# A change to a kernel

A Trainium2 kernel in raw Bass. Each change is traced through the code before it is run; then its result is given, and at the end why.

## The inputs

The reference program's inputs, by name, type and shape:

~~~text
x: float32 [16, 64, 128, 128]
L0_conv_bias: float32 [1, 64, 1, 1]
L0_conv_up_filter: float32 [12, 12]
L0_conv_dn_filter: float32 [12, 12]
L1_conv_ln1_w: float32 [1, 64, 1, 1]
L1_conv_ln1_b: float32 [1, 64, 1, 1]
L1_conv_pw1_w: float32 [128, 64]
L1_conv_pw1_b: float32 [128]
L1_conv_dw_w: float32 [128, 1, 3, 3]
L1_conv_dw_b: float32 [128]
L1_conv_sca_w: float32 [64, 64]
L1_conv_sca_b: float32 [64]
L1_conv_pw2_w: float32 [64, 64]
L1_conv_pw2_b: float32 [64]
L1_conv_ln2_w: float32 [1, 64, 1, 1]
L1_conv_ln2_b: float32 [1, 64, 1, 1]
L1_conv_pw3_w: float32 [128, 64]
L1_conv_pw3_b: float32 [128]
L1_conv_pw4_w: float32 [64, 64]
L1_conv_pw4_b: float32 [64]
L1_conv_beta1: float32 [1, 64, 1, 1]
L1_conv_beta2: float32 [1, 64, 1, 1]
~~~

## The kernel

This version passes the check below. Parts that the changes do not touch are left out, as marked.

~~~python
from contextlib import ExitStack
import concourse.bass as bass
from concourse import mybir
F32 = mybir.dt.float32
F32R = mybir.dt.float32r
BF16 = mybir.dt.bfloat16
I32 = mybir.dt.int32
ALU = mybir.AluOpType
ACT = mybir.ActivationFunctionType
AX = mybir.AxisListType
P = 128
UP = 2 * P
TAPS = 12
PAD_LO = (TAPS - 1) // 2
PAIRS = TAPS + 1
CENTRE = TAPS // 2 - 1
SLOPE = 0.2
GAIN = float(2.0 ** 0.5)
RANK1_TOL = 2.0 ** -21
LN_EPS = 1e-6
def build(nc, x, bias, up_filter, dn_filter, ln1_w, ln1_b, pw1_w, pw1_b, dw_w, dw_b, sca_w, sca_b,
          pw2_w, pw2_b, ln2_w, ln2_b, pw3_w, pw3_b, pw4_w, pw4_b, beta1, beta2, out):
    B, C, H, W = x.shape
    assert (C, H, W) == (64, P, P) and tuple(up_filter.shape) == (TAPS, TAPS)
    IMGS = B * C
    STEPS = IMGS // 2
    HW = H * W
    HALF = HW // 2
    CHUNK_ROWS = 16
    CHUNKS = H // CHUNK_ROWS
    BLOCK_ROWS = 4
    BLOCKS = CHUNK_ROWS // BLOCK_ROWS
    N = BLOCK_ROWS * W
    TAIL = HALF // N
    l0_out = nc.dram_tensor("l0_out", [IMGS, H, W], F32, kind="Internal").ap()
# ... lines 36 to 39 left out
    with ExitStack() as ctx:
        def sb(name, shape, dt=F32):
            return ctx.enter_context(nc.sbuf_tensor(name, shape, dt))
        def sem(name):
            return ctx.enter_context(nc.semaphore(name))
        bank = [ctx.enter_context(nc.psum_tensor(f"bank{i}", [P, 512], F32)) for i in range(8)]
# ... lines 46 to 48 left out
        def prep_only(pattern, **dims):
            n = 1
            for d in dims.values():
                n *= d
            taken[0] += n
            assert taken[0] <= stage_home.shape[-1]
            return stage_home[:, taken[0] - n:taken[0]].rearrange(pattern, **dims)
# ... lines 56 to 63 left out
        BAND = 2 * UP
        tap_of = sb("tap_of", [P, BAND], I32)
        res = sb("res", [P, HALF])
        gate = sb("gate", [P, HALF])
        split = sb("split", [P, 2, CHUNK_ROWS + 2, W + 2], F32R)
        paired = sb("paired", [P, 2, CHUNK_ROWS + 2, W + 2], F32R)
        masked = gate[:, 0:PAIRS * BAND].rearrange("p (t o) -> p t o", t=PAIRS)
        t_out = sb("t_out", [P, 2, 2, N])
        part = sb("part", [P, 4, 2, N], F32R)
        col_pair = sb("col_pair", [P, 2, CHUNK_ROWS, W], F32R)
        band = t_out[:, :, :, :].rearrange("p a b n -> p (a b n)")[:, 0:2 * BAND].rearrange(
            "p (a o) -> p a o", a=2)
        band_hi, band_lo = (part[:, s, :, :].rearrange("p h n -> p (h n)").rearrange("p (a o) -> p a o", a=2)
                            for s in range(2))
        used = {}
        def work(home, pattern, **dims):
            n = 1
            for d in dims.values():
                n *= d
            at = used.get(id(home), 0)
            used[id(home)] = at + n
            assert at + n <= home.shape[-1]
            return home[:, at:at + n].rearrange(pattern, **dims)
# ... lines 87 to 101 left out
        PADW = W + 6
# ... lines 103 to 111 left out
        w_hi = sb("w_hi", [P, 9, P], F32R)
        w_lo_pair = sb("w_lo_pair", [P, 3, P], F32R)
        w_lo_col = sb("w_lo_col", [P, P], F32R)
        w_lo_last = sb("w_lo_last", [P, P], F32R)
# ... lines 116 to 118 left out
        ident = prep_only("p (a b) -> p (a b)", a=1, b=P)
        swap = sb("swap", [P, P])
        diag_of = sb("diag_of", [P, P], I32)
        part_of = sb("part_of", [P, P], I32)
        w_nat = prep_only("p (n a c) -> p n a c", n=5, a=2, c=C)
        dwc = sb("dwc", [P, 9])
        colsum = sb("colsum", [P, 8])
        corr_o = prep_only("p (a b) -> p (a b)", a=1, b=P)
        corr = sb("corr", [P, P])
        corr_part = sb("corr_part", [P, P], BF16)
        edge_cols = sb("edge_cols", [P, BLOCK_ROWS, 2], BF16)
        edge_top = sb("edge_top", [P, W], BF16)
        edge_bottom = sb("edge_bottom", [P, W], BF16)
        wbd2 = sb("wbd2", [P, P])
        wbd2_b = sb("wbd2_b", [P, P])
        wbd3 = sb("wbd3", [P, 2, P])
        wbd3_b = sb("wbd3_b", [P, 2, P])
        wbd4 = sb("wbd4", [P, P])
        wsca = sb("wsca", [P, P])
# ... lines 138 to 142 left out
        col_o = sb("col_o", [P, 4])
# ... lines 144 to 148 left out
        ln2ab = sb("ln2ab", [P, 2])
        bias3 = sb("bias3", [P, 2])
        gsum = sb("gsum", [P, CHUNKS * BLOCKS // 2])
        gtot = sb("gtot", [P, 1])
        attn = sb("attn", [P, 1])
        filt_landed = sem("filt_landed")
        const_landed = sem("const_landed")
        tap_index = sem("tap_index")
        dve_prep = sem("dve_prep")
        taps_ready = sem("taps_ready")
        corr_ready = sem("corr_ready")
        consts_ready = sem("consts_ready")
        bias_spread = sem("bias_spread")
        bands_ready = sem("bands_ready")
        x_landed = [sem(f"x_landed{i}") for i in range(2)]
        x_biased = sem("x_biased")
        x_hi_ready = sem("x_hi_ready")
        x_split = sem("x_split")
        s1_done = sem("s1_done")
# ... lines 168 to 182 left out
        g_zeroed = sem("g_zeroed")
        g_biased = sem("g_biased")
        g_up_done = sem("g_up_done")
        g_scaled = sem("g_scaled")
        g_z_ready = sem("g_z_ready")
        g_down_done = sem("g_down_done")
        g_y_ready = sem("g_y_ready")
        g_stored = [sem(f"g_stored{i}") for i in range(2)]
        pe_prep = sem("pe_prep")
        w1_ready = sem("w1_ready")
        res_landed = [sem(f"res_landed{i}") for i in range(4)]
        stage_landed = [sem(f"stage_landed{i}") for i in range(2)]
        pads_zeroed = sem("pads_zeroed")
        pair_top = sem("pair_top")
        pair_bottom = sem("pair_bottom")
        col_lower = sem("col_lower")
        col_upper = sem("col_upper")
        first_landed = sem("first_landed")
        chunk_landed = [sem(f"chunk_landed{i}") for i in range(2)]
# ... lines 202 to 232 left out
        u2_done = sem("u2_done")
        u1_done = sem("u1_done")
        tgate2_ready = sem("tgate2_ready")
        gate2_ready = sem("gate2_ready")
        pw4_done = sem("pw4_done")
        sum_ready = sem("sum_ready")
        outb_ready = sem("outb_ready")
        out_stored = [sem(f"out_stored{i}") for i in range(2)]
        block = ctx.enter_context(nc.Block())
        def each_step(eng, step, lags):
            def live(g):
                return [0 <= g - lag < STEPS for lag in range(lags)]
            for g in range(8):
                step(g, g // 2, g % 4, live(g))
            with eng.Fori(2, STEPS // 4) as i:
                for k in range(4):
                    step(i * 4 + k, i * 2 + k // 2, k, [True] * lags)
            for g in range(STEPS, STEPS + lags - 1):
                step(g, g // 2, g % 4, live(g))
        UNITS = IMGS // 4
        def each_unit(eng, unit, lag):
            for u in range(4):
                unit(u, u % 2, True, u >= 1)
            with eng.Fori(2, UNITS // 2) as i:
                for k in range(2):
                    unit(i * 2 + k, k, True, True)
            if lag:
                unit(UNITS, 0, False, True)
        def by_rank(eng, separable, general):
            eng.wait_ge(rank_known, 1)
            flag = eng.value_load(is_rank1[0:1, 0:1], min_val=0, max_val=1)
            with eng.If(flag > 0):
                separable()
            with eng.Else():
                general()
        def each_batch(eng, batch):
            batch(0, True, False, B > 1)
            if B > 2:
                batch(1, True, True, True)
            if B > 3:
                with eng.Fori(0, B - 3) as i:
                    batch(i + 2, True, True, True)
            if B > 1:
                batch(B - 1, True, True, False)
            batch(B, False, True, False)
        SLOTS = CHUNKS * BLOCKS
        PW2_AT = 2
        LN2_AT = PW2_AT + TAIL // 2
        FFN_AT = LN2_AT + 3
        BN1_AT = LN2_AT - 1
        LN1_AT = BN1_AT + TAIL
        SPLIT_AT = SLOTS - BLOCKS
        PIECES = ((0, 6), (6, 12), (12, CHUNK_ROWS + 2))
        PIECE_AT = ((0,), (1,), (2,), ())
        def ln2_index(b):
            return 2 * b if not (isinstance(b, int) and b == B) else 2 * B - 1
        @block.sync
        def _(sp):
# ... lines 291 to 295 left out
            def load(u, slot, wait):
                if wait:
                    sp.wait_ge(x_biased, u - 1)
                sp.dma_start(raw[:, slot, :, :], x_rows[:, bass.ds(u * 4, 4), :]).then_inc(x_landed[slot], 16)
            def store(u, slot):
                sp.wait_ge(y_ready, u * 2 + 2)
                sp.dma_start(l0_rows[:, bass.ds(u * 4, 4), :], y[:, slot, :, :]).then_inc(y_stored[slot], 16)
            def load_chunk(b, c, slot, wait=True):
                q = b * CHUNKS + c
                if wait:
# ... lines 306 to 309 left out
                    sp.wait_ge(col_upper, q - 1)
                    sp.sem_inc(sp_waited, 1)
                lo = 1 if c == 0 else 0
                n = CHUNK_ROWS + 2 - lo - (1 if c == CHUNKS - 1 else 0)
# ... lines 314 to 317 left out
            def load_first(biased_count, early):
                if early:
                    for slot in range(2):
                        sp.wait_ge(y_stored[slot], 16 * (C // 8))
                for s in range(2):
                    sp.dma_start(gate[64 * s:64 * s + 64, :], l0_half[s, 0:C, :]).then_inc(first_landed, 16)
                load_chunk(0, 0, 0, False)
                sp.wait_ge(biased_count, UNITS)
                load_chunk(0, 1, 1, False)
            def separable():
                AHEAD = 4
                for u in range(AHEAD + 2):
                    load(u, u % 2, u >= 2)
                    if u >= AHEAD:
                        store(u - AHEAD, u % 2)
                with sp.Fori(3, UNITS // 2) as i:
                    for k in range(2):
                        load(i * 2 + k, k, True)
                        store(i * 2 + k - AHEAD, k)
                load_first(x_biased, True)
                for u in range(UNITS - AHEAD, UNITS):
                    store(u, u % 2)
                for slot in range(2):
                    sp.wait_ge(y_stored[slot], 16 * (UNITS // 2))
            def general():
                def unit(u, slot, now, before):
                    if now:
                        if not (isinstance(u, int) and u < 2):
                            sp.wait_ge(g_biased, u - 1)
                        sp.dma_start(raw2[:, slot, :, :], x_rows[:, bass.ds(u * 4, 4), :]
                                     ).then_inc(g_landed[slot], 16)
                    if before:
                        sp.wait_ge(g_y_ready, u)
                        sp.dma_start(l0_rows[:, bass.ds(u * 4 - 4, 4), :], y2[:, 1 - slot, :, :]
                                     ).then_inc(g_stored[1 - slot], 16)
# ... lines 353 to 357 left out
            def load_stage(b, q):
                slot = q % 2
                sp.wait_ge(bn1_done, b * TAIL + q * 2 - 2)
                sp.sem_inc(sp_waited, 1)
                for s in range(2):
                    sp.dma_start(stage[64 * s:64 * s + 64, slot, :],
                                 l0_half[s, bass.ds(b * C, C), q * 2 * N:(q + 1) * 2 * N]
                                 ).then_inc(stage_landed[slot], 16)
            def load_res(b, q):
                if not (isinstance(b, int) and b == 0):
                    sp.wait_ge(sum_ready, b * TAIL - TAIL + q * 4 + 4)
                    sp.sem_inc(sp_waited, 1)
                for s in range(2):
                    sp.dma_start(res[64 * s:64 * s + 64, q * 4 * N:(q + 1) * 4 * N],
                                 l0_half[s, bass.ds(b * C, C), q * 4 * N:(q + 1) * 4 * N]
                                 ).then_inc(res_landed[q], 16)
            def store_out(b, q):
                slot = q % 2
                sp.wait_ge(outb_ready, b * TAIL + q * 2 + 2)
                sp.sem_inc(sp_waited, 1)
                for s in range(2):
                    sp.dma_start(out_half[s, bass.ds(b * C, C), q * 2 * N:(q + 1) * 2 * N],
                                 t_out[64 * s:64 * s + 64, slot, :, :].rearrange("p a n -> p (a n)")
                                 ).then_inc(out_stored[slot], 16)
            def batch(b, conv, tail, nxt):
                def stages(*parts):
                    for q in parts if nxt else ():
                        load_stage(b + 1, q)
                def stores(*parts):
                    for q in parts if tail else ():
                        store_out(b - 1, q)
                def residuals(*parts):
                    for q in parts if conv else ():
                        load_res(b, q)
# ... lines 392 to 423 left out
        def _(pool):
            for lo, n, base, step, per_row in ((0, UP, PAD_LO + 1, -1, 2), (UP, P, PAD_LO, -2, 1),
                                               (UP + P, P, P + PAD_LO, -2, 1)):
                pool.iota(tap_of[:, lo:lo + n], [[step, n]], base=base,
                          channel_multiplier=per_row).then_inc(tap_index, 1)
            pool.iota(diag_of[:, :], [[-1, P]], base=0, channel_multiplier=1).then_inc(tap_index, 1)
            for n, at in enumerate(range(0, P, 32)):
                pool.wait_ge(tap_index, 4 + n)
                pool.iota(part_of[at:at + 32, :], [[0, P]], base=0, channel_multiplier=1).then_inc(tap_index, 1)
            pool.wait_ge(tap_index, 8)
            pool.memset(col_pair[:, :, :, 0:1].bitcast(F32), 0.0).then_inc(tap_index, 1)
            pool.memset(corr_o[:, :], 0.0).then_inc(tap_index, 1)
            pool.memset(wbd2[:, :], 0.0).then_inc(tap_index, 1)
            pool.memset(wbd3[:, :, :], 0.0).then_inc(tap_index, 1)
            pool.memset(wbd4[:, :], 0.0).then_inc(tap_index, 1)
            pool.wait_ge(filt_landed, 48)
            for b in range(1, B):
                pool.tensor_copy(bias_bc[:, b, :], bias_bc[:, 0, :]).then_inc(bias_spread, 1)
            if B > 1:
                pool.wait_ge(bias_spread, B - 1)
            bias_flat = bias_bc[:, :, :].rearrange("p b c -> p (b c)")
            def separable():
                def unit(u, slot, now, before):
                    pool.wait_ge(x_landed[slot], (u - slot) * 8 + 16)
                    pool.tensor_tensor(biased[:, slot, :, :], raw[:, slot, :, :],
                                       bias_flat[:, bass.ds(u * 4, 4)].unsqueeze(2).to_broadcast([P, 4, W]),
                                       ALU.add).then_inc(x_biased, 1)
                    pool.wait_ge(x_hi_ready, u + 1)
                    pool.tensor_tensor(x_lo[:, slot, :, :], biased[:, slot, :, :], x_hi[:, slot, :, :],
                                       ALU.subtract).then_inc(x_split, 1)
                each_unit(pool, unit, False)
                pool.wait_ge(s4_done, STEPS)
            def general():
                pool.memset(x_pad[:, :, :, :], 0.0).then_inc(g_zeroed, 1)
                pool.memset(z_pad[:, :, :, :, :, :], 0.0).then_inc(g_zeroed, 1)
                pool.wait_ge(g_zeroed, 2)
                def unit(u, slot, now, before):
                    pool.wait_ge(g_landed[slot], (u - slot) * 8 + 16)
                    if not (isinstance(u, int) and u < 2):
                        pool.wait_ge(g_up_done, u * 4 - 4)
                    pool.tensor_tensor(x_pad[:, slot, :, 3:3 + W], raw2[:, slot, :, :],
                                       bias_flat[:, bass.ds(u * 4, 4)].unsqueeze(2).to_broadcast([P, 4, W]),
                                       ALU.add).then_inc(g_biased, 1)
                each_unit(pool, unit, False)
            by_rank(pool, separable, general)
# ... lines 469 to 473 left out
            def split_lo(b, c, piece):
                slot, q = c % 2, b * CHUNKS + c
                lo, hi = PIECES[piece]
                if c == 0:
                    lo = max(lo, 1)
                if c == CHUNKS - 1:
                    hi = min(hi, CHUNK_ROWS + 1)
                if piece == 0:
                    pool.wait_ge(split_hi, q + 1)
                pool.tensor_tensor(split[C:P, slot, lo:hi, 1:W + 1], rawc[C:P, slot, lo:hi, :],
                                   split[C:P, slot, lo:hi, 1:W + 1], ALU.subtract).then_inc(split_done, 1)
                pool.wait_ge(split_done, q * len(PIECES) + piece + 1)
            def tail_lo(source, hi_ready, n, slot, done):
                pool.wait_ge(hi_ready, n + 1)
                pool.tensor_tensor(part[:, slot, 1, :], source, part[:, slot, 0, :],
                                   ALU.subtract).then_inc(done, 1)
                pool.wait_ge(done, n + 1)
            for piece in range(len(PIECES)):
# ... lines 492 to 512 left out
        def _(pe):
            def parts(t, a, lo, n):
                return t[:, a, lo:lo + n]
            def step(g, u, k, live):
                if live[2]:
# ... lines 518 to 523 left out
                    for m in range(2):
                        for n, (xp, wp) in enumerate(((x_hi, band_lo), (x_hi, band_hi), (x_lo, band_hi))):
                            mm = nc.tensor.matmul(bank[0][:, m * UP:(m + 1) * UP], xp[:, slot, pos + m, :],
                                                  parts(wp, 0, 0, UP), start=(m == 0 and n == 0),
                                                  stop=(n == 2), skip_group_check=True)
                    mm.then_inc(s1_done, 1)
                if live[3]:
                    h, par = g - 3, (k - 3) % 2
                    pe.wait_ge(s1_out, h + 1)
                    for c in range(2):
                        if not (isinstance(h, int) and h < 1):
                            pe.wait_ge(z_ready, h * 2 - 1 + c)
                        for n, (wp, dp) in enumerate(((band_lo, s1_hi), (band_hi, s1_hi), (band_hi, s1_lo))):
                            mm = nc.tensor.matmul(bank[1 + c][:, :], parts(wp, 1, c * P, P),
                                                  dp[:, par, :, :].rearrange("p m u -> p (m u)"),
                                                  start=(n == 0), stop=(n == 2))
                        mm.then_inc(s2_done, 1)
                if live[4]:
                    h, par = g - 4, k % 2
# ... lines 543 to 546 left out
                    for n in range(8):
                        r, m, c = n // 4, n // 2 % 2, n % 2
                        mm = nc.tensor.matmul(acc[:, r, m, :], z[:, par, c, m, r * P:(r + 1) * P],
                                              parts(band, 1, UP + c * P, P),
                                              start=(n == 0), stop=(c == 1), skip_group_check=True)
                    mm.then_inc(s3_done, 1)
                if live[5]:
                    h, par = g - 5, (k - 5) % 2
                    pe.wait_ge(s3_out, h + 1)
                    if not (isinstance(h, int) and h < 1):
                        pe.wait_ge(y_ready, h)
                    for r in range(2):
                        for n, (wp, dp) in enumerate(((band_lo, s3_hi), (band_hi, s3_hi), (band_hi, s3_lo))):
                            mm = nc.tensor.matmul(bank[4][:, 0:2 * W], parts(wp, 0, UP + r * P, P),
                                                  dp[:, par, r, :], start=(r == 0 and n == 0),
                                                  stop=(r == 1 and n == 2))
                    mm.then_inc(s4_done, 1)
            for t in range(9):
                pe.wait_ge(taps_ready, t + 1)
                if t >= 1:
                    pe.wait_ge(w1_ready, t)
                nc.tensor.matmul(bank[5][:, 0:P], masked[:, t, 0:P], ident[:, :],
                                 start=True, stop=True).then_inc(pe_prep, 1)
            pe.wait_ge(corr_ready, 1)
            nc.tensor.matmul(bank[6][:, 0:P], corr_o[:, :], ident[:, :], start=True, stop=True)
            nc.tensor.matmul(bank[6][:, P:2 * P], w_nat[:, 1, :, :].rearrange("p a c -> p (a c)"),
                             ident[:, :], start=True, stop=True)
            for n, at in ((2, 2 * P), (3, 2 * P + C), (4, 3 * P)):
                mm = nc.tensor.matmul(bank[6][:, at:at + C], w_nat[0:C, n, :, :].rearrange("p a c -> p (a c)"),
                                      ident[0:C, 0:C], start=True, stop=True)
            mm.then_inc(pe_prep, 1)
            def separable():
                pe.wait_ge(bands_ready, 1)
                each_step(pe, step, 6)
            def general():
                pe.wait_ge(g_bands, 1)
                pe.wait_ge(g_zeroed, 2)
                def unit(u, slot, now, before):
                    if now:
                        pe.wait_ge(g_biased, u + 1)
                        for q in range(2):
                            for h in range(2):
# ... lines 589 to 592 left out
                                for t in taps:
                                    at = 3 + (t + q - 6) // 2
                                    mm = nc.tensor.matmul(acc[:, :], band2[:, t, h * P:(h + 1) * P],
                                                          x_pad[:, slot, :, at:at + W],
                                                          start=(t == q), stop=(t == taps[-1]))
                                mm.then_inc(g_up_done, 1)
                    if before:
                        pe.wait_ge(g_z_ready, u * 4)
# ... lines 601 to 603 left out
                        for t in range(PAIRS):
                            q = (t + 1) % 2
                            at = 3 + (t - 5 - q) // 2
                            for h in range(2):
# ... lines 608 to 610 left out
                                n += 1
                        mm.then_inc(g_down_done, 1)
                each_unit(pe, unit, True)
            by_rank(pe, separable, general)
            def conv_block(b, i):
# ... lines 616 to 623 left out
                if not (isinstance(b, int) and b == 0 and i < 3):
                    pe.wait_ge(gate_done, n - (1, 1, 4)[i] if i < 3 else n - 2)
                acc = bank[i % 3]
                def window(tile, t):
                    lo = BLOCK_ROWS * j + t // 3
                    return tile[:, slot, lo:lo + BLOCK_ROWS, t % 3:t % 3 + W]
# ... lines 630 to 645 left out
                for t in range(9):
                    mm = nc.tensor.matmul(acc[:, :], w_hi[:, t, :], window(split, t), start=False,
                                          stop=(t == 8), skip_group_check=True)
                mm.then_inc(conv_done, 1)
            def swap_stats(n):
                pe.wait_ge(mv_ready, n + 1)
                nc.tensor.matmul(bank[7][:, 0:2], swap[:, :], mv[:, :], start=True,
                                 stop=True).then_inc(mv_swapped, 1)
# ... lines 654 to 656 left out
            def three_terms(acc, w, data):
                nc.tensor.matmul(acc[:, :], w[:, 1, :], data[:, 0, :], start=True, stop=False)
                nc.tensor.matmul(acc[:, :], w[:, 0, :], data[:, 0, :], start=False, stop=False)
                return nc.tensor.matmul(acc[:, :], w[:, 0, :], data[:, 1, :], start=False, stop=True)
            def pw2_block(b, j):
                if j >= 2:
                    pe.wait_ge(x2_ready, b * TAIL + j - 1)
                elif not (isinstance(b, int) and b == 0):
                    pe.wait_ge(sum_ready, b * TAIL - 1 + j)
                pe.wait_ge(gate_parts, b * TAIL + j + 1)
                three_terms(bank[3 + j % 2], w2_part, part[:, j % 4, :, :]).then_inc(pw2_done, 1)
# ... lines 668 to 712 left out
            def col_load(n, src, lo=0):
                for s in range(2):
                    act.dma_start(col[64 * s:64 * s + 64, n:n + 1], src[lo:lo + C, :]).then_inc(const_landed, 16)
# ... lines 716 to 762 left out
            def general():
                act.wait_ge(g_zeroed, 2)
                def unit(u, slot, now, before):
                    for n in range(4):
                        q, h = n // 2, n % 2
                        act.wait_ge(g_up_done, u * 4 + n + 1)
                        if n == 0 and not (isinstance(u, int) and u < 2):
                            act.wait_ge(g_down_done, u - 1)
                        nc.scalar.activation(z_pad[:, slot, q, h, :, 3:3 + W],
                                             bank[n][:, :].rearrange("p (m w) -> p m w", w=W),
                                             ACT.Copy, scale=SLOPE).then_inc(g_scaled, 1)
                each_unit(act, unit, False)
            by_rank(act, lambda: each_step(act, step, 6), general)
            act.wait_ge(consts_ready, 1)
            def norm_chunk(b, c):
                slot = c % 2
                lo, hi = (1 if c == 0 else 0), CHUNK_ROWS + (1 if c == CHUNKS - 1 else 2)
                act.wait_ge(chunk_landed[slot], b * (16 * CHUNKS) + (c - slot) * 16 + 32)
                flat = rawc[:, slot, lo:hi, :].rearrange("p r w -> p (r w)")
                nc.scalar.activation(flat, flat, ACT.Identity, bias=ln1ab[:, 1:2],
                                     scale=ln1ab[:, 0:1]).then_inc(chunk_normed, 1)
            def pair_chunk(b, c):
                slot, q = c % 2, b * CHUNKS + c
                lo, hi = (1 if c == 0 else 0), CHUNK_ROWS + (1 if c == CHUNKS - 1 else 2)
                act.wait_ge(chunk_normed, q + 1)
                if not (isinstance(b, int) and b == 0 and c < 2):
                    act.wait_ge(conv_done, (q - 1) * BLOCKS)
                nc.scalar.activation(paired[0:C, slot, lo:hi, 1:W + 1], rawc[0:C, slot, lo:hi, :],
                                     ACT.Copy).then_inc(pair_top, 1)
            def col_chunk(b, c):
                slot = c % 2
                rows = CHUNK_ROWS - (1 if c == CHUNKS - 1 else 0)
                nc.scalar.activation(col_pair[0:C, slot, 0:rows, 1:W], rawc[0:C, slot, 2:2 + rows, 0:W - 1],
                                     ACT.Copy).then_inc(col_lower, 1)
            def gate_block(b, i):
                n = b * SLOTS + i
                act.wait_ge(conv_done, n + 1)
                if not (isinstance(b, int) and b == 0 and i < 2):
                    act.wait_ge(gate_done, n - 1)
                nc.scalar.activation(t_gate[:, i % 2, :], bank[i % 3][C:P, :], ACT.Identity,
                                     bias=col_o[C:P, 2:3]).then_inc(tgate_ready, 1)
            def sqrt_var(n):
                act.wait_ge(var_ready, n + 1)
                nc.scalar.activation(lnt[:, 4:5], lnt[:, 3:4], ACT.Sqrt).then_inc(std_ready, 1)
            def gate_hi(b, j):
                if j >= 4:
                    act.wait_ge(pw2_done, b * TAIL + j - 3)
                nc.scalar.activation(part[:, j % 4, 0, :], gate[:, j * N:(j + 1) * N],
                                     ACT.Copy).then_inc(gate_hi_ready, 1)
            def x2_hi(b, j):
                act.wait_ge(x2_ready, b * TAIL + (TAIL if j < 2 else j + 1))
                if j >= 2:
                    act.wait_ge(u1_done, b * TAIL + j - 1)
                nc.scalar.activation(part[:, j % 2, 0, :], res[:, j * N:(j + 1) * N],
                                     ACT.Copy).then_inc(x2_hi_ready, 1)
# ... lines 818 to 886 left out
        def _(dve):
            made = [0]
            def prep(ins):
                made[0] += 1
                ins.then_inc(dve_prep, 1)
                dve.wait_ge(dve_prep, made[0])
            dve.wait_ge(filt_landed, 48)
            prep(nc.vector.memset(factor[:, :, :], 0.0))
# ... lines 895 to 919 left out
            dve.sem_inc(rank_known, 1)
            dve.wait_ge(tap_index, 13)
            for a in range(2):
                for lo, hi, f in ((0, UP, 0), (UP, BAND, 1)):
                    for t in range(PAIRS):
                        ins = nc.vector.tensor_scalar(masked[:, t, lo:hi], tap_of[:, lo:hi], float(t),
                                                      pairs[:, 2 * f + a, t:t + 1], ALU.is_equal, ALU.mult)
                    prep(ins)
                prep(nc.vector.tensor_reduce(band[:, a, :], masked[:, :, :].rearrange("p t o -> p o t"),
                                             AX.X, ALU.add))
            prep(nc.vector.tensor_copy(band_hi[:, :, :], band[:, :, :]))
            prep(nc.vector.tensor_tensor(band_lo[:, :, :], band[:, :, :], band_hi[:, :, :], ALU.subtract))
            dve.sem_inc(bands_ready, 1)
            prep(nc.vector.tensor_scalar(ident[:, :], diag_of[:, :], 0.0, None, ALU.is_equal))
            prep(nc.vector.tensor_scalar(swap[:, :], diag_of[:, :], float(C), None, ALU.is_equal))
            prep(nc.vector.tensor_scalar(corr[:, :], diag_of[:, :], float(-C), None, ALU.is_equal))
            prep(nc.vector.tensor_tensor(swap[:, :], swap[:, :], corr[:, :], ALU.add))
            dve.wait_ge(const_landed, 16 * 35)
            for t in range(9):
                prep(nc.vector.tensor_scalar(masked[:, t, 0:P], w_nat[:, 0, :, :].rearrange("p a c -> p (a c)"),
                                             dwc[:, t:t + 1], None, ALU.mult))
                dve.sem_inc(taps_ready, 1)
            def tap_sum(n, view, negate=False):
                prep(nc.vector.tensor_reduce(colsum[:, 0:1], view, AX.X, ALU.add, negate=negate))
                prep(nc.vector.tensor_tensor(corr_o[:, n:n + 1], colsum[:, 0:1], col_o[:, 1:2], ALU.mult))
            for n, view in enumerate((dwc[:, 0:3], dwc[:, 6:9], dwc[:, 0:9:3], dwc[:, 2:9:3])):
                tap_sum(n, view)
                prep(nc.vector.tensor_scalar(corr_o[:, n:n + 1], corr_o[:, n:n + 1], -1.0, None, ALU.mult))
            for n, t in enumerate((0, 2, 6, 8)):
                tap_sum(4 + n, dwc[:, t:t + 1])
            for at in (32, 64):
                prep(nc.vector.tensor_copy(corr_o[:, at:at + 8], corr_o[:, 0:8]))
            prep(nc.vector.tensor_reduce(colsum[:, 0:1], dwc[:, :], AX.X, ALU.add))
            prep(nc.vector.scalar_tensor_tensor(out=col_o[:, 2:3], in0=colsum[:, 0:1], scalar=col_o[:, 1:2],
                                                in1=col_o[:, 0:1], op0=ALU.mult, op1=ALU.add))
            dve.sem_inc(corr_ready, 1)
            def where(dst, n):
                return nc.vector.tensor_scalar(dst, part_of[:, 0:1] if dst.shape[-1] == 1 else part_of[:, :],
                                               float(n), None, ALU.is_equal)
            prep(where(edge_top[:, :], 0))
            prep(where(edge_bottom[:, :], 1))
            for dst, corners in ((edge_top, (4, 5)), (edge_bottom, (6, 7))):
                for at, n in zip((0, W - 1), corners):
                    prep(where(colsum[:, 0:1], n))
                    prep(nc.vector.tensor_tensor(dst[:, at:at + 1], dst[:, at:at + 1], colsum[:, 0:1], ALU.add))
            for r in range(BLOCK_ROWS):
                for s in range(2):
                    prep(where(edge_cols[:, r, s:s + 1], 2 + s))
            prep(nc.vector.memset(w_lo_last[:, :].bitcast(F32), 0.0))
            for t in range(9):
                dve.wait_ge(pe_prep, t + 1)
                prep(nc.vector.tensor_copy(w_hi[:, t, :], bank[5][:, 0:P]))
                lanes = slice(C, P) if t in (3, 4, 5, 7) else slice(0, C)
                low = w_lo_pair[lanes, t % 3, :] if t < 6 else w_lo_col[lanes, :] if t < 8 else w_lo_last[lanes, :]
                nc.vector.tensor_tensor(low, bank[5][lanes, 0:P], w_hi[lanes, t, :],
                                        ALU.subtract).then_inc(w1_ready, 1)
            dve.wait_ge(pe_prep, 10)
            prep(nc.vector.tensor_copy(corr[:, :], bank[6][:, 0:P]))
            prep(nc.vector.tensor_copy(corr_part[:, :], corr[:, :]))
            for first in (32, 64):
                for at in range(first, 96, 32):
                    lanes = slice(at, at + 32)
                    prep(nc.vector.tensor_tensor(corr[lanes, :], corr[lanes, :], corr_part[lanes, :], ALU.subtract))
                    prep(nc.vector.tensor_copy(corr_part[lanes, :], corr[lanes, :]))
            for s in range(2):
                lanes, own = slice(64 * s, 64 * s + 64), slice(64 * s, 64 * s + 64)
                for o in range(2):
                    prep(nc.vector.tensor_copy(wbd3[lanes, o, own], bank[6][lanes, P + C * o:P + C * o + C]))
                prep(nc.vector.tensor_copy(wbd2[lanes, own], bank[6][lanes, 2 * P:2 * P + C]))
                prep(nc.vector.tensor_copy(wbd4[lanes, own], bank[6][lanes, 2 * P + C:3 * P]))
                prep(nc.vector.tensor_scalar(wsca[:, own], bank[6][:, 3 * P:3 * P + C], 1.0 / HW, None, ALU.mult))
            prep(nc.vector.tensor_copy(w4_part[:, 0, :], wbd4[:, :]))
            prep(nc.vector.tensor_tensor(w4_part[:, 1, :], wbd4[:, :], w4_part[:, 0, :], ALU.subtract))
            prep(nc.vector.tensor_tensor(colsum[:, 1:2], col[:, PW2B:PW2B + 1], col[:, BETA1:BETA1 + 1], ALU.mult))
            prep(nc.vector.scalar_tensor_tensor(out=col[:, OUTB:OUTB + 1], in0=col[:, PW4B:PW4B + 1],
                                                scalar=col[:, BETA2:BETA2 + 1], in1=colsum[:, 1:2],
                                                op0=ALU.mult, op1=ALU.add))
            dve.sem_inc(consts_ready, 1)
            def step(g, u, k, live):
                if live[2]:
                    h, par = g - 2, k % 2
                    dve.wait_ge(s1_hi_ready, h + 1)
                    nc.vector.tensor_tensor(s1_lo[:, par, :, :].rearrange("p m u -> p (m u)"), bank[0][:, :],
                                            s1_hi[:, par, :, :].rearrange("p m u -> p (m u)"),
                                            ALU.subtract).then_inc(s1_out, 1)
                if live[3]:
                    h, par = g - 3, (k - 3) % 2
# ... lines 1007 to 1010 left out
                if live[4]:
                    h, par = g - 4, k % 2
                    dve.wait_ge(s3_hi_ready, h + 1)
                    nc.vector.tensor_tensor(s3_lo[:, par, :, :].rearrange("p r n -> p (r n)"), bank[3][:, :],
                                            s3_hi[:, par, :, :].rearrange("p r n -> p (r n)"),
                                            ALU.subtract).then_inc(s3_out, 1)
                if live[5]:
                    h, kk = g - 5, (k - 5) % 4
# ... lines 1019 to 1024 left out
            def general():
                made2 = [0]
                def link(ins):
                    made2[0] += 1
                    ins.then_inc(g_chain, 1)
                    dve.wait_ge(g_chain, made2[0])
                link(nc.vector.memset(filt_pad[:, :, :, :], 0.0))
# ... lines 1032 to 1063 left out
            def bn_first(j):
                if j == 0:
                    dve.wait_ge(first_landed, 32)
                nc.vector.bn_stats(stats1[:, j, :], gate[:, j * N:(j + 1) * N]).then_inc(bn1_done, 1)
            def separable():
                def step_and_stats(g, u, k, live):
                    step(g, u, k, live)
                    if isinstance(g, int) and g >= STEPS:
                        for j in range(4 * (g - STEPS), min(4 * (g - STEPS) + 4, TAIL)):
                            bn_first(j)
                each_step(dve, step_and_stats, 6)
            def general_and_stats():
                general()
                for j in range(TAIL):
                    bn_first(j)
            by_rank(dve, separable, general_and_stats)
            CHAIN = 9
            def halves_stats(n, stats):
                dve.sem_inc(stats_made, 1)
                nc.vector.bn_aggr(mv[:, :], stats[:, :, :].rearrange("p a b -> p (a b)")).then_inc(mv_ready, 1)
            def norm_coefs(n, w, b_, ab, ready):
                count = [0]
                def link(ins):
                    count[0] += 1
                    ins.then_inc(ln_chain, 1)
                    dve.wait_ge(ln_chain, n * CHAIN + count[0])
                dve.wait_ge(mv_ready, n + 1)
# ... lines 1091 to 1094 left out
                link(nc.vector.tensor_scalar(lnt[:, 1:2], lnt[:, 1:2], 0.5, LN_EPS, ALU.mult, ALU.add))
                nc.vector.tensor_tensor(lnt[:, 3:4], lnt[:, 1:2], lnt[:, 2:3], ALU.add).then_inc(var_ready, 1)
                dve.wait_ge(std_ready, n + 1)
                link(nc.vector.reciprocal(lnt[:, 5:6], lnt[:, 4:5]))
# ... lines 1099 to 1103 left out
            def bn1(b, j):
                slot = j // 2 % 2
                if j % 2 == 0:
                    dve.wait_ge(stage_landed[slot], (b - 1) * (8 * TAIL) + (j // 4 + 1) * 32)
                nc.vector.bn_stats(stats1[:, j, :], stage[:, slot, j % 2 * N:(j % 2 + 1) * N]
                                   ).then_inc(bn1_done, 1)
# ... lines 1110 to 1124 left out
            def pair_chunk(b, c):
                slot, q = c % 2, b * CHUNKS + c
                hi = CHUNK_ROWS + (1 if c == CHUNKS - 1 else 2)
                nc.vector.tensor_copy(paired[C:P, slot, 0:hi - 1, 1:W + 1],
                                      rawc[C:P, slot, 1:hi, :]).then_inc(pair_bottom, 1)
                rows = CHUNK_ROWS - (1 if c == CHUNKS - 1 else 0)
                nc.vector.tensor_copy(col_pair[C:P, slot, 0:rows, :],
                                      rawc[C:P, slot, 2:2 + rows, :]).then_inc(col_upper, 1)
            def gate_block(b, i, tail):
                n = b * SLOTS + i
                half, at = i // TAIL, i % TAIL
                dve.wait_ge(tgate_ready, n + 1)
                if tail and half == 0:
                    dve.wait_ge(gate_parts, (b - 1) * TAIL + at + 1)
                lanes = slice(64 * half, 64 * half + 64)
                nc.vector.scalar_tensor_tensor(
                    out=gate[lanes, at * N:(at + 1) * N], in0=bank[i % 3][0:C, :], scalar=col_o[0:C, 2:3],
                    in1=t_gate[:, i % 2, :], op0=ALU.add, op1=ALU.mult,
                    accum_out=gsum[lanes, at:at + 1]).then_inc(gate_done, 1)
# ... lines 1144 to 1156 left out
            def gate_ffn(b, j):
                n = b * TAIL + j
                dve.wait_ge(tgate2_ready, n + 1)
                dve.wait_ge(u1_done, n + 1)
                if not (isinstance(b, int) and b == 0 and j < 2):
                    dve.wait_ge(gate2_parts, n - 1)
                nc.vector.scalar_tensor_tensor(out=gate2[:, j % 2, :], in0=bank[6][:, :],
                                               scalar=bias3[:, 0:1], in1=t_gate2[:, j % 2, :],
                                               op0=ALU.add, op1=ALU.mult).then_inc(gate2_ready, 1)
            def add_ffn(b, o):
                slot = o // 2 % 2
                dve.wait_ge(pw4_done, b * TAIL + o + 1)
                if o % 2 == 0 and not (isinstance(b, int) and b == 0 and o < 4):
                    dve.wait_ge(out_stored[slot], b * (8 * TAIL) + o // 4 * 32)
                nc.vector.scalar_tensor_tensor(out=t_out[:, slot, o % 2, :], in0=bank[3 + o % 2][:, :],
                                               scalar=col[:, BETA2:BETA2 + 1],
                                               in1=res[:, o * N:(o + 1) * N],
                                               op0=ALU.mult, op1=ALU.add).then_inc(sum_ready, 1)
# ... lines 1175 to 1232 left out
NAMES = ["x", "L0_conv_bias", "L0_conv_up_filter", "L0_conv_dn_filter", "L1_conv_ln1_w", "L1_conv_ln1_b",
# ... lines 1234 to 1236 left out
def kernel(**inputs):
# ... lines 1238 to 1242 left out
    for name in NAMES:
        a = np.ascontiguousarray(inputs[name])
        arrays[f"in_{name}"] = a
        args.append(nc.dram_tensor(f"in_{name}", a.shape, mybir.dt.from_np(a.dtype), kind="ExternalInput").ap())
    shape = inputs["x"].shape
    args.append(nc.dram_tensor("out_y", shape, F32, kind="ExternalOutput").ap())
# ... lines 1249 to 1252 left out
~~~

## The check

Each version is built for the chip and then run in the instruction-level simulator with its race detector on. The run must end, and the outputs must be finite and agree with the reference within bounds. A version can fail by a data race, a semaphore race, a deadlock, NaN or inf, wrong values, a read of memory that it has not written, or a refusal by the build. The simulator fills memory that was never written with NaN and refuses most reads of bytes that still belong to an earlier tile. The race detector takes semaphore waits and drains, with what follows from them, as order. Queue order serves between TensorE's matmuls and transposes, except in the row-tile case below; on another engine it does not order a compute instruction's write after an earlier compute instruction's read, whatever the distance. It also counts as data races, when nothing orders them, two engines on one PSUM bank and 32-partition quadrant, reads included; two matmuls from different row tiles of one tiling mode into one bank and quadrant; and two Pool instructions in which different Q7 cores both read or both write the same 16 partitions, the cores being counted from each operand's start partition. A wait on an engine's compute instruction covers its earlier compute instructions. Most reads of SBUF or PSUM bytes last written under another tensor's name are refused, padding included.

## Change 1, to the kernel above

~~~diff
--- before.py
+++ after.py
@@ -70,6 +70,7 @@
         masked = gate[:, 0:PAIRS * BAND].rearrange("p (t o) -> p t o", t=PAIRS)
         t_out = sb("t_out", [P, 2, 2, N])
         part = sb("part", [P, 4, 2, N], F32R)
+        tapped = gate[:, PAIRS * BAND:PAIRS * BAND + 9 * P].rearrange("p (t o) -> p t o", t=9)
         col_pair = sb("col_pair", [P, 2, CHUNK_ROWS, W], F32R)
         band = t_out[:, :, :, :].rearrange("p a b n -> p (a b n)")[:, 0:2 * BAND].rearrange(
             "p (a o) -> p a o", a=2)
@@ -155,6 +156,7 @@
         const_landed = sem("const_landed")
         tap_index = sem("tap_index")
         dve_prep = sem("dve_prep")
+        pool_prep = sem("pool_prep")
         taps_ready = sem("taps_ready")
         corr_ready = sem("corr_ready")
         consts_ready = sem("consts_ready")
@@ -189,7 +191,6 @@
         g_y_ready = sem("g_y_ready")
         g_stored = [sem(f"g_stored{i}") for i in range(2)]
         pe_prep = sem("pe_prep")
-        w1_ready = sem("w1_ready")
         res_landed = [sem(f"res_landed{i}") for i in range(4)]
         stage_landed = [sem(f"stage_landed{i}") for i in range(2)]
         pads_zeroed = sem("pads_zeroed")
@@ -239,6 +240,8 @@
         outb_ready = sem("outb_ready")
         out_stored = [sem(f"out_stored{i}") for i in range(2)]
         block = ctx.enter_context(nc.Block())
+        def tap_bank(t):
+            return bank[5 + t // 4][:, t % 4 * P:t % 4 * P + P]
         def each_step(eng, step, lags):
             def live(g):
                 return [0 <= g - lag < STEPS for lag in range(lags)]
@@ -436,6 +439,47 @@
             pool.memset(wbd2[:, :], 0.0).then_inc(tap_index, 1)
             pool.memset(wbd3[:, :, :], 0.0).then_inc(tap_index, 1)
             pool.memset(wbd4[:, :], 0.0).then_inc(tap_index, 1)
+            made = [0]
+            def prep(ins):
+                made[0] += 1
+                ins.then_inc(pool_prep, 1)
+                pool.wait_ge(pool_prep, made[0])
+            pool.wait_ge(tap_index, 13)
+            prep(nc.gpsimd.tensor_scalar(ident[:, :], diag_of[:, :], 0.0, None, ALU.is_equal))
+            prep(nc.gpsimd.tensor_scalar(swap[:, :], diag_of[:, :], float(C), None, ALU.is_equal))
+            prep(nc.gpsimd.tensor_scalar(corr[:, :], diag_of[:, :], float(-C), None, ALU.is_equal))
+            prep(nc.gpsimd.tensor_tensor(swap[:, :], swap[:, :], corr[:, :], ALU.add))
+            pool.wait_ge(const_landed, 16 * 35)
+            for t in range(9):
+                prep(nc.gpsimd.tensor_scalar(tapped[:, t, :], w_nat[:, 0, :, :].rearrange("p a c -> p (a c)"),
+                                             dwc[:, t:t + 1], None, ALU.mult))
+            pool.sem_inc(taps_ready, 1)
+            def sum_taps(taps):
+                prep(nc.gpsimd.tensor_copy(colsum[:, 0:1], dwc[:, taps[0]:taps[0] + 1]))
+                for t in taps[1:]:
+                    prep(nc.gpsimd.tensor_tensor(colsum[:, 0:1], colsum[:, 0:1], dwc[:, t:t + 1], ALU.add))
+            for n, taps in enumerate(((0, 1, 2), (6, 7, 8), (0, 3, 6), (2, 5, 8), (0,), (2,), (6,), (8,))):
+                sum_taps(taps)
+                prep(nc.gpsimd.tensor_tensor(corr_o[:, n:n + 1], colsum[:, 0:1], col_o[:, 1:2], ALU.mult))
+            prep(nc.gpsimd.tensor_scalar(corr_o[:, 0:4], corr_o[:, 0:4], -1.0, None, ALU.mult))
+            for at in (32, 64):
+                prep(nc.gpsimd.tensor_copy(corr_o[:, at:at + 8], corr_o[:, 0:8]))
+            sum_taps(range(9))
+            prep(nc.gpsimd.tensor_tensor(col_o[:, 2:3], colsum[:, 0:1], col_o[:, 1:2], ALU.mult))
+            prep(nc.gpsimd.tensor_tensor(col_o[:, 2:3], col_o[:, 2:3], col_o[:, 0:1], ALU.add))
+            pool.sem_inc(corr_ready, 1)
+            def where(dst, n):
+                return nc.gpsimd.tensor_scalar(dst, part_of[:, 0:1] if dst.shape[-1] == 1 else part_of[:, :],
+                                               float(n), None, ALU.is_equal)
+            prep(where(edge_top[:, :], 0))
+            prep(where(edge_bottom[:, :], 1))
+            for dst, corners in ((edge_top, (4, 5)), (edge_bottom, (6, 7))):
+                for at, n in zip((0, W - 1), corners):
+                    prep(where(colsum[:, 0:1], n))
+                    prep(nc.gpsimd.tensor_tensor(dst[:, at:at + 1], dst[:, at:at + 1], colsum[:, 0:1], ALU.add))
+            for r in range(BLOCK_ROWS):
+                for s in range(2):
+                    prep(where(edge_cols[:, r, s:s + 1], 2 + s))
             pool.wait_ge(filt_landed, 48)
             for b in range(1, B):
                 pool.tensor_copy(bias_bc[:, b, :], bias_bc[:, 0, :]).then_inc(bias_spread, 1)
@@ -561,18 +605,16 @@
                                                   dp[:, par, r, :], start=(r == 0 and n == 0),
                                                   stop=(r == 1 and n == 2))
                     mm.then_inc(s4_done, 1)
+            pe.wait_ge(taps_ready, 1)
             for t in range(9):
-                pe.wait_ge(taps_ready, t + 1)
-                if t >= 1:
-                    pe.wait_ge(w1_ready, t)
-                nc.tensor.matmul(bank[5][:, 0:P], masked[:, t, 0:P], ident[:, :],
+                nc.tensor.matmul(tap_bank(t), tapped[:, t, :], ident[:, :],
                                  start=True, stop=True).then_inc(pe_prep, 1)
             pe.wait_ge(corr_ready, 1)
-            nc.tensor.matmul(bank[6][:, 0:P], corr_o[:, :], ident[:, :], start=True, stop=True)
-            nc.tensor.matmul(bank[6][:, P:2 * P], w_nat[:, 1, :, :].rearrange("p a c -> p (a c)"),
+            nc.tensor.matmul(bank[7][:, P:2 * P], corr_o[:, :], ident[:, :], start=True, stop=True)
+            nc.tensor.matmul(bank[7][:, 2 * P:3 * P], w_nat[:, 1, :, :].rearrange("p a c -> p (a c)"),
                              ident[:, :], start=True, stop=True)
-            for n, at in ((2, 2 * P), (3, 2 * P + C), (4, 3 * P)):
-                mm = nc.tensor.matmul(bank[6][:, at:at + C], w_nat[0:C, n, :, :].rearrange("p a c -> p (a c)"),
+            for n, dst in ((2, bank[7][:, 3 * P:3 * P + C]), (3, bank[7][:, 3 * P + C:4 * P]), (4, bank[4][:, 0:C])):
+                mm = nc.tensor.matmul(dst, w_nat[0:C, n, :, :].rearrange("p a c -> p (a c)"),
                                       ident[0:C, 0:C], start=True, stop=True)
             mm.then_inc(pe_prep, 1)
             def separable():
@@ -930,51 +972,14 @@
             prep(nc.vector.tensor_copy(band_hi[:, :, :], band[:, :, :]))
             prep(nc.vector.tensor_tensor(band_lo[:, :, :], band[:, :, :], band_hi[:, :, :], ALU.subtract))
             dve.sem_inc(bands_ready, 1)
-            prep(nc.vector.tensor_scalar(ident[:, :], diag_of[:, :], 0.0, None, ALU.is_equal))
-            prep(nc.vector.tensor_scalar(swap[:, :], diag_of[:, :], float(C), None, ALU.is_equal))
-            prep(nc.vector.tensor_scalar(corr[:, :], diag_of[:, :], float(-C), None, ALU.is_equal))
-            prep(nc.vector.tensor_tensor(swap[:, :], swap[:, :], corr[:, :], ALU.add))
-            dve.wait_ge(const_landed, 16 * 35)
+            prep(nc.vector.memset(w_lo_last[:, :].bitcast(F32), 0.0))
+            dve.wait_ge(pe_prep, 10)
             for t in range(9):
-                prep(nc.vector.tensor_scalar(masked[:, t, 0:P], w_nat[:, 0, :, :].rearrange("p a c -> p (a c)"),
-                                             dwc[:, t:t + 1], None, ALU.mult))
-                dve.sem_inc(taps_ready, 1)
-            def tap_sum(n, view, negate=False):
-                prep(nc.vector.tensor_reduce(colsum[:, 0:1], view, AX.X, ALU.add, negate=negate))
-                prep(nc.vector.tensor_tensor(corr_o[:, n:n + 1], colsum[:, 0:1], col_o[:, 1:2], ALU.mult))
-            for n, view in enumerate((dwc[:, 0:3], dwc[:, 6:9], dwc[:, 0:9:3], dwc[:, 2:9:3])):
-                tap_sum(n, view)
-                prep(nc.vector.tensor_scalar(corr_o[:, n:n + 1], corr_o[:, n:n + 1], -1.0, None, ALU.mult))
-            for n, t in enumerate((0, 2, 6, 8)):
-                tap_sum(4 + n, dwc[:, t:t + 1])
-            for at in (32, 64):
-                prep(nc.vector.tensor_copy(corr_o[:, at:at + 8], corr_o[:, 0:8]))
-            prep(nc.vector.tensor_reduce(colsum[:, 0:1], dwc[:, :], AX.X, ALU.add))
-            prep(nc.vector.scalar_tensor_tensor(out=col_o[:, 2:3], in0=colsum[:, 0:1], scalar=col_o[:, 1:2],
-                                                in1=col_o[:, 0:1], op0=ALU.mult, op1=ALU.add))
-            dve.sem_inc(corr_ready, 1)
-            def where(dst, n):
-                return nc.vector.tensor_scalar(dst, part_of[:, 0:1] if dst.shape[-1] == 1 else part_of[:, :],
-                                               float(n), None, ALU.is_equal)
-            prep(where(edge_top[:, :], 0))
-            prep(where(edge_bottom[:, :], 1))
-            for dst, corners in ((edge_top, (4, 5)), (edge_bottom, (6, 7))):
-                for at, n in zip((0, W - 1), corners):
-                    prep(where(colsum[:, 0:1], n))
-                    prep(nc.vector.tensor_tensor(dst[:, at:at + 1], dst[:, at:at + 1], colsum[:, 0:1], ALU.add))
-            for r in range(BLOCK_ROWS):
-                for s in range(2):
-                    prep(where(edge_cols[:, r, s:s + 1], 2 + s))
-            prep(nc.vector.memset(w_lo_last[:, :].bitcast(F32), 0.0))
-            for t in range(9):
-                dve.wait_ge(pe_prep, t + 1)
-                prep(nc.vector.tensor_copy(w_hi[:, t, :], bank[5][:, 0:P]))
+                prep(nc.vector.tensor_copy(w_hi[:, t, :], tap_bank(t)))
                 lanes = slice(C, P) if t in (3, 4, 5, 7) else slice(0, C)
                 low = w_lo_pair[lanes, t % 3, :] if t < 6 else w_lo_col[lanes, :] if t < 8 else w_lo_last[lanes, :]
-                nc.vector.tensor_tensor(low, bank[5][lanes, 0:P], w_hi[lanes, t, :],
-                                        ALU.subtract).then_inc(w1_ready, 1)
-            dve.wait_ge(pe_prep, 10)
-            prep(nc.vector.tensor_copy(corr[:, :], bank[6][:, 0:P]))
+                prep(nc.vector.tensor_tensor(low, tap_bank(t)[lanes, :], w_hi[lanes, t, :], ALU.subtract))
+            prep(nc.vector.tensor_copy(corr[:, :], bank[7][:, P:2 * P]))
             prep(nc.vector.tensor_copy(corr_part[:, :], corr[:, :]))
             for first in (32, 64):
                 for at in range(first, 96, 32):
@@ -984,10 +989,10 @@
             for s in range(2):
                 lanes, own = slice(64 * s, 64 * s + 64), slice(64 * s, 64 * s + 64)
                 for o in range(2):
-                    prep(nc.vector.tensor_copy(wbd3[lanes, o, own], bank[6][lanes, P + C * o:P + C * o + C]))
-                prep(nc.vector.tensor_copy(wbd2[lanes, own], bank[6][lanes, 2 * P:2 * P + C]))
-                prep(nc.vector.tensor_copy(wbd4[lanes, own], bank[6][lanes, 2 * P + C:3 * P]))
-                prep(nc.vector.tensor_scalar(wsca[:, own], bank[6][:, 3 * P:3 * P + C], 1.0 / HW, None, ALU.mult))
+                    prep(nc.vector.tensor_copy(wbd3[lanes, o, own], bank[7][lanes, 2 * P + C * o:2 * P + C * o + C]))
+                prep(nc.vector.tensor_copy(wbd2[lanes, own], bank[7][lanes, 3 * P:3 * P + C]))
+                prep(nc.vector.tensor_copy(wbd4[lanes, own], bank[7][lanes, 3 * P + C:4 * P]))
+                prep(nc.vector.tensor_scalar(wsca[:, own], bank[4][:, 0:C], 1.0 / HW, None, ALU.mult))
             prep(nc.vector.tensor_copy(w4_part[:, 0, :], wbd4[:, :]))
             prep(nc.vector.tensor_tensor(w4_part[:, 1, :], wbd4[:, :], w4_part[:, 0, :], ALU.subtract))
             prep(nc.vector.tensor_tensor(colsum[:, 1:2], col[:, PW2B:PW2B + 1], col[:, BETA1:BETA1 + 1], ALU.mult))
~~~

### Trace

1. The diff, hunk by hunk.
- New view `tapped`, SBUF, inside `gate` after `masked`, shape [P, 9, P].
- New semaphore `pool_prep`.
- Semaphore `w1_ready` removed.
- New helper `tap_bank(t)`: banks 5, 6, 7, 128 columns each.
- Pool gains the preparation of `ident`, `swap`, `corr`, `tapped`, `colsum`, `corr_o`, `col_o[:, 2:3]`, `edge_top`, `edge_bottom`, `edge_cols`; increments `taps_ready` once and `corr_ready` once.
- PE waits once on `taps_ready`, writes `tap_bank(t)`; the other products move from bank 6 to bank 7 and `bank[4][:, 0:C]`.
- DVE loses that preparation, with its wait on `const_landed`; waits on `pe_prep >= 10` once, reads `tap_bank(t)` and bank 7.
- DVE reads of `wbd3`, `wbd2`, `wbd4`, `wsca` sources move to banks 7 and 4.

2. Does `tapped` fit and stay clear of `masked`? BAND = 512, PAIRS = 13, so `masked` is columns 0..6655. `tapped` is 6656..7807. HALF = 8192. It fits, and Pool's writes are disjoint from DVE's writes to `masked`. The later DMA into `gate` in `load_first` follows `y_stored`, hence PE steps queued after the matmuls that read `tapped`. The general-path call of `load_first` is left out.

3. PSUM layout of the new preparation. t = 0..3: bank 5, columns 0, 128, 256, 384. t = 4..7: bank 6, same columns. t = 8: bank 7, 0..127. Bank 7 then takes `corr` at 128..255, `w_nat[:, 1]` at 256..383, n = 2 at 384..447, n = 3 at 448..511. No overlap. Every matmul is `start=True, stop=True`; the Trainium skill, "PSUM — Partial Sum Buffer", says such a matmul clears the written-bits of the bank and leaves data alone, so earlier products remain readable. DVE's read offsets, `2 * P + C * o`, `3 * P`, `3 * P + C`, `P:2 * P`, match the writes one for one.

4. Do DVE's reads follow PE's writes? `pe_prep` gets 9 from the tap matmuls and 1 from the last `mm`, total 10. `dve.wait_ge(pe_prep, 10)` precedes every read of banks 4 to 7 and covers all earlier PE instructions. No reuse of one region between taps remains, so `w1_ready` has nothing left to guard within the preparation. Read after write is closed.

5. Pool's chain. `tap_index` counts 3 + 1 + 4 iotas = 8, plus 5 memsets = 13, agreeing with `pool.wait_ge(tap_index, 13)`; that orders `diag_of`, `part_of` and the `corr_o` memset first. Every new instruction passes through `prep`, which waits for its own completion. All operands start at partition 0 with 128 partitions and lie in SBUF, so no PSUM operand reaches GpSimd and each core keeps its own partitions. `w_nat`, `dwc`, `col_o` are read after `const_landed >= 560`. Whether the builder accepts `is_equal` from I32 and a pointer scalar on GpSimd: the Trainium skill does not say; that stays a residual build risk. Values: the sums (0,1,2), (6,7,8), (0,3,6), (2,5,8) match the old views, negated in `corr_o[:, 0:4]`; corners match.

6. The waits DVE lost. `const_landed` now reaches DVE by Pool → `taps_ready` → PE → `pe_prep >= 10`, so the reads of `col` are ordered. Pool's write and read of `corr` precede `taps_ready`, so DVE's overwrite of `corr` is ordered as well.

7. Who now shares `colsum`? After `pool.sem_inc(corr_ready, 1)`, Pool goes on to write and read `colsum[:, 0:1]` for the corners. DVE writes `colsum[:, 1:2]`. Different bytes of SBUF, 4 apart. No conflict.

8. Edge tensors. Pool writes them after `corr_ready`, with no later signal of their own. Their readers are in the left-out lines of `conv_block`. Pool's later increments (`x_split`, `g_zeroed`) come after the `prep` waits, and PE waits on one of these in either path before the convolution, so the writes are ordered before any PE read there.

9. Write after read on the banks: does PE overwrite a bank DVE is still reading in preparation? Before the change, DVE read only banks 5 and 6 in preparation. Now it reads `bank[4][:, 0:C]` twice, for s = 0 and 1, in `tensor_scalar(wsca[:, own], bank[4][:, 0:C], ...)`. The next PE write to bank 4 is in `step`: `matmul(bank[4][:, 0:2 * W], ...)` under `live[5]`, first at g = 5, h = 0, columns 0..255, overlapping 0..63. Its wait is `pe.wait_ge(s3_out, h + 1)`. `s3_out` is incremented by a DVE `tensor_tensor` in DVE's `step`, which is queued after the whole preparation, and each preparation instruction completed through `prep`. So s3_out >= 1 implies the `wsca` reads are finished. Closed for the separable path.

10. Other writers in the separable path. Bank 0 (g = 2) and banks 1, 2 (g = 3) are not read in preparation. At g = 4 `acc` is defined in left-out lines; DVE reads `bank[3]` for s3, so the printed lines point to bank 3. Its waits and any alternation with another bank are left out. That stage reads `z`, whose producer on DVE lies after the preparation, and the s2 stage already waits on `s1_out`, a DVE increment after the preparation, at g = 3. PE waits on its own queue, so every PE instruction from g = 3 on issues after DVE's preparation ends. Closed whatever the bank.

11. General path. ACT reads `bank[n]` for n = 0..3, so the up stage writes banks 0 to 3, untouched by the preparation. PE first waits on `g_bands`, whose increment is left out; DVE's `general` runs after its preparation. The down stage waits on `g_z_ready`; its bank and the producer are left out. Nothing printed puts a write to banks 4 to 7 ahead of DVE's reads.

12. Later bank 7 use. `swap_stats` writes `bank[7][:, 0:2]` after `mv_ready`, a DVE increment far after the preparation. `swap` is now written by Pool before `taps_ready`, which PE has waited on. ACT touches no bank 4 to 7 before its step waits, which derive from PE.

13. Deadlock? Pool now blocks on `const_landed`, fed by DMAs; the printed `col_load` is on ACT, the surrounding waits are left out. PE's preparation needs only Pool. DVE's `rank_known` and `bands_ready` need `filt_landed` and `tap_index >= 13`, neither behind Pool's new block. `pe_prep >= 10` needs only Pool and PE. No cycle in the printed lines. `taps_ready` and `corr_ready` each get one sequencer increment, issued after a completed `prep` wait, against waits for 1.

14. Weighing. Counts agree, the PSUM regions are disjoint, and every moved read has an ordering chain. The riskiest new access is DVE's read of `bank[4][:, 0:C]` against the s4 matmul into bank 4, closed by `pe.wait_ge(s3_out, h + 1)`. The remaining risk is a build refusal of a GpSimd instruction form, then an ordering in left-out lines. The forecast is a pass.

Verdict before the run: it passes the check (chance of passing: 66 in 100).

### Result

The version passed the check.

## Why change 1 passed

A near version failed with a data race:

~~~text
PsumBankConflict: PSUM bank conflict (core 0): DVE READ(bank5) and the earlier PE WRITE(bank5) both use PSUM bank 5, partitions 0-31, and nothing orders them: the earlier instruction is PE instruction #4 and engine DVE is only synchronized with PE instructions through #1.
Prior Instruction I-2281 :  PE Matmult out=[dt.float32@bank5_set+384:[[512, 128], [1, 128]]] in=[dt.float32@stage_set+864:[[2048, 128], [1, 128]], dt.float32@gate_set+7040:[[8192, 128], [1, 128]]] start_tensor_calc=True stop_tensor_calc=True tile_size=(128, 128) tile_position=(0, 0)  update:S[pe_prep]++1
[cut]
~~~

From that version to this one:

~~~diff
--- before.py
+++ after.py
@@ -974,11 +974,10 @@
             dve.sem_inc(bands_ready, 1)
             prep(nc.vector.memset(w_lo_last[:, :].bitcast(F32), 0.0))
+            dve.wait_ge(pe_prep, 10)
             for t in range(9):
-                dve.wait_ge(pe_prep, t + 1)
                 prep(nc.vector.tensor_copy(w_hi[:, t, :], tap_bank(t)))
                 lanes = slice(C, P) if t in (3, 4, 5, 7) else slice(0, C)
                 low = w_lo_pair[lanes, t % 3, :] if t < 6 else w_lo_col[lanes, :] if t < 8 else w_lo_last[lanes, :]
                 prep(nc.vector.tensor_tensor(low, tap_bank(t)[lanes, :], w_hi[lanes, t, :], ALU.subtract))
-            dve.wait_ge(pe_prep, 10)
             prep(nc.vector.tensor_copy(corr[:, :], bank[7][:, P:2 * P]))
             prep(nc.vector.tensor_copy(corr_part[:, :], corr[:, :]))
~~~

The most fragile place is the new packing in `tap_bank(t)`: taps 0 to 3 share bank 5, taps 4 to 7 share bank 6, and tap 8 shares bank 7 with four later products. With `w1_ready` gone, PE issues the nine tap matmuls back to back; the later products wait only on `corr_ready`. The deciding rule is in the Trainium skill, "PSUM — Partial Sum Buffer": two engines on one bank and 32-partition quadrant collide even at disjoint columns. The check counts it the same way.

The line that holds it is `dve.wait_ge(pe_prep, 10)` ahead of the tap loop: 9 tap increments plus 1 on the last `mm`, so all preparation matmuls are finished before DVE touches PSUM.

The near version waited `pe_prep >= t + 1`. At t = 0 that covers only PE #1, while I-2281, PE #4, writes `bank5_set+384` from `gate_set+7040`, which is 6656 + 3 × 128, tap 3. The DVE read is likely the copy into `w_hi[:, 0, :]` from columns 0..127: other bytes, same bank.

The per-tap wait also stands in the original kernel, where `pe.wait_ge(w1_ready, t)` held each tap matmul after the first until DVE had finished with bank 5. The run was in the simulator; a chip run is not run.

The trace in hindsight. Step 4 decided it: it counted `pe_prep` to 10 and placed that wait before every preparation read of banks 4 to 7. It framed this as read after write and never named the bank rule, so "No reuse of one region between taps remains, so `w1_ready` has nothing left to guard" gives too weak a reason: the near version also has disjoint regions and failed; the moved wait is what replaces `w1_ready`. Step 14 ranked the read of `bank[4][:, 0:C]` as the riskiest new access, whereas the near version failed on the packed taps in bank 5. The result settles step 5's doubt: the build accepts the GpSimd forms. Steps 2, 8, 10, 11, 12 and 13 rested partly on left-out lines; the simulator raised no race or deadlock on the path that this run took.

To carry over. When several matmul outputs are packed into one PSUM bank and the handshake back from the reader is removed, check that the reader's wait covers every matmul into that bank and quadrant, not only the one whose columns it reads.
